# A change to a kernel

A Trainium2 kernel in raw Bass. Each change is traced through the code before it is run; then its result is given, and at the end why.

## The inputs

The reference program's inputs, by name, type and shape:

~~~text
x: float32 [2, 256, 512]
ctx_4096: float32 [2, 512, 512]
mask_1x1xSxS2_ff0: float32 [1, 1, 256, 512]
L0_xattn_x1_scale: float32 [1]
L0_xattn_x1_zp: float32 [1]
L0_xattn_x2_scale: float32 [1]
L0_xattn_x2_zp: float32 [1]
L0_ffn_w1: int32 [5504, 64]
L0_ffn_s1: float32 [11008]
L0_ffn_w2: int32 [5504, 64]
L0_ffn_s2: float32 [11008]
L0_ffn_w3: int32 [5504, 64]
L0_ffn_s3: float32 [11008]
L1_xattn_q_proj_w: float32 [4096, 512]
L1_xattn_k_proj_w: float32 [1024, 512]
L1_xattn_v_proj_w: float32 [1024, 512]
L1_xattn_o_proj_w: float32 [512, 4096]
L1_xattn_q_norm_w: float32 [128]
L1_xattn_k_norm_w: float32 [128]
L1_ffn_gate_w: float32 [8, 512]
L1_ffn_gate_b: float32 [8]
L1_ffn_expert_w: float32 [8, 512, 512]
L1_ffn_expert_b: float32 [8, 512]
~~~

## The kernel

This version passes the check below. Parts that the changes do not touch are left out, as marked.

~~~python
from contextlib import ExitStack
import concourse.bass as bass
from concourse import mybir
ALU = mybir.AluOpType
ACT = mybir.ActivationFunctionType
AX = mybir.AxisListType
F32 = mybir.dt.float32
F16 = mybir.dt.float16
BF16 = mybir.dt.bfloat16
I32 = mybir.dt.int32
P = 128
B, S, S2, D = 2, 256, 512, 512
T = B * S // P
C = D // P
KT = S2 // P
HEADS, KV, HD = 32, 8, 128
REP = HEADS // KV
G = KV * B
QT = S // P
GROUP = 64
HIDDEN = 1376
HT = -(-HIDDEN // P)
EXPERTS = 8
EPS = 1e-5
Q_BANKS = [0, 1, 4, 5]
Q_PIECES = [[0, 1], [2], [3], []]
W_SCALE = 64.0
P_SCALE = 1024.0
O_SCALE = 16.0
ROUND = 12582912.0
MID = 128.0
BIG = 3.0e38
WV, WQ, WO, WE = 4, 6, 14, 22
ITEMS = 30
ITEM = 2048
FFN_INT, FFN_SC = 1024, 1536
def kernel_program(nc, x_in, stream, nat_in, ffn_int, ffn_scale, mask_in, small_in, shift_in, ident_in, bias_in, out):
    with ExitStack() as ctx:
        def sem(name):
            return ctx.enter_context(nc.semaphore(name))
        arena = ctx.enter_context(nc.sbuf_tensor("arena", [P, 204 * 256], F32))
        def at(kib, n, dtype):
            words = n if dtype in (F32, I32) else n // 2
            a = arena[:, kib * 256:kib * 256 + words]
            return a if dtype == F32 else a.bitcast(dtype)
        x_res = at(0, T * D, F32).rearrange("p (t d) -> p t d", t=T)
# ... lines 47 to 94 left out
        def sb(name, shape, dtype):
            return ctx.enter_context(nc.sbuf_tensor(name, shape, dtype))
        ident = sb("ident", [P, P], F32)
        ident_b = sb("ident_b", [P, P], BF16)
        ones_b = sb("ones_b", [P, P], BF16)
        small = sb("small", [P, 56], F32)
        shift = sb("shift", [P, 6], I32)
        eps = sb("eps", [P, 1], F32)
        cst = sb("cst", [P, 12], F32)
# ... lines 104 to 106 left out
        ln_mv = sb("ln_mv", [P, T, 2], F32)
        ln_sd = sb("ln_sd", [P, T], F32)
        ln_r = sb("ln_r", [P, T], F32)
# ... lines 110 to 120 left out
        first = sb("first", [P, T], F32)
        onehot = sb("onehot", [P, T, EXPERTS], F32)
        onehot_s = sb("onehot_s", [P, T, EXPERTS], F32)
        bank = [ctx.enter_context(nc.psum_tensor(f"bank{i}", [P, 512], F32)) for i in range(8)]
        const_in = sem("const_in")
        x_loaded = sem("x_loaded")
# ... lines 127 to 133 left out
        cst_ready = sem("cst_ready")
# ... lines 135 to 139 left out
        ln_std = sem("ln_std")
        ln_rstd = sem("ln_rstd")
# ... lines 142 to 158 left out
        n_unit = sem("n_unit")
# ... lines 160 to 203 left out
        def wait(eng, s, count):
            if not (isinstance(count, int) and count <= 0):
                eng.wait_ge(s, count)
        def chunks(a):
            return a.rearrange("p (c n) -> p c n", c=C)
        def cut_target(item):
            if item in (0, 2):
                b = item // 2
                return cT_hi[:, :, b * S2:(b + 1) * S2], cT_lo[:, :, b * S2:(b + 1) * S2]
            return chunks(wk_hi[:, item // 2, :]), chunks(wk_lo[:, item // 2, :])
        block = ctx.enter_context(nc.Block())
        @block.sync
        def _(sp):
            def load_item(r, slot):
                sp.wait_ge(cut_lo, 2 * C if isinstance(r, int) and r < 4 else C * (r - 1))
                sp.dma_start(ring[:, slot, :], stream[r]).then_inc(ring_in[slot], 16)
            def load_ffn(j, par):
                wait(sp, w2_scaled, j - 1)
                sp.dma_start(raw_int[par], ffn_int[j]).then_inc(ffn_in[par], 16)
                sp.dma_start(raw_sc[par], ffn_scale[j]).then_inc(ffn_in[par], 16)
            for c in range(C):
                for r in range(2):
                    sp.dma_start(ring[:, r, c * 512:(c + 1) * 512],
                                 stream[r][:, c * 512:(c + 1) * 512]).then_inc(start_in[c], 16)
            sp.dma_start(x_res, x_in.rearrange("(t p) d -> p t d", p=P)).then_inc(x_loaded, 16)
            sp.dma_start(small[:], small_in).then_inc(const_in, 16)
            sp.dma_start(shift[:], shift_in).then_inc(const_in, 16)
            sp.dma_start(ident[:], ident_in).then_inc(const_in, 16)
            load_item(2, 0)
            load_item(3, 1)
            for b in range(B):
                sp.dma_start(nat[:, b, :], nat_in[b]).then_inc(nat_loaded[b], 16)
            load_ffn(0, 0)
            load_ffn(1, 1)
            for r in range(4, 8):
                load_item(r, r % 2)
            with sp.Fori(1, HT // 2) as m:
                load_ffn(2 * m, 0)
                load_ffn(2 * m + 1, 1)
            load_ffn(HT - 1, 0)
            sp.wait_ge(w2_scaled, HT - 1)
            sp.dma_start(mask, mask_in.rearrange("(q p) n -> p q n", p=P)).then_inc(mask_loaded, 16)
            with sp.Fori(4, WE // 2) as m:
                load_item(2 * m, 0)
                load_item(2 * m + 1, 1)
            sp.wait_ge(scored, 8 * G)
            sp.dma_start(bias_f, bias_in).then_inc(bias_loaded, 16)
            with sp.Fori(WE // 2, ITEMS // 2) as m:
                load_item(2 * m, 0)
                load_item(2 * m + 1, 1)
            for t in range(T):
                sp.wait_ge(e_added, T * (EXPERTS - 1) + t + 1)
                sp.dma_start(out[t * P:(t + 1) * P, :], x_res[:, t, :]).then_inc(out_stored, 16)
            sp.wait_ge(out_stored, 16 * T)
        @block.gpsimd
        def _(pool):
            steps = [0]
            def then(ins):
                steps[0] += 1
                ins.then_inc(pool_step, 1)
                pool.wait_ge(pool_step, steps[0])
            pool.wait_ge(cst_ready, 1)
            pool.wait_ge(ln_rstd, 1)
            for t in range(T):
                then(nc.gpsimd.tensor_scalar(xn[:, t, :], x_res[:, t, :], ln_mv[:, t, 0:1], ln_r[:, t:t + 1],
                                             ALU.subtract, ALU.mult))
                nc.gpsimd.tensor_scalar(xn[:, t, :], xn[:, t, :], cst[:, 0:1], small[:, 1:2],
                                        ALU.mult, ALU.add).then_inc(x_scaled, 1)
            for b in range(B):
                pool.wait_ge(nat_loaded[b], 16)
# ... lines 274 to 276 left out
            def scale_w2(j, par):
                pool.wait_ge(w2_float, j + 1)
                nc.gpsimd.tensor_tensor(w2_f[par], w2_f[par], raw_sc[par][:, 1024:1536], ALU.mult).then_inc(w2_scaled, 1)
            def scale_w13(j, par):
                pool.wait_ge(ffn_in[par], 16 * (j + 2 - par))
                pool.wait_ge(w13_float, j + 1)
                nc.gpsimd.tensor_tensor(w13_f[par], w13_f[par], raw_sc[par][:, 0:1024], ALU.mult).then_inc(
                    w13_scaled, 1)
# ... lines 285 to 295 left out
            def normalise(k, u):
                pool.wait_ge(inverted, k + 1)
                nc.gpsimd.tensor_tensor(xn[:, u % 4, :], xn[:, u % 4, :],
                                        inv_p[:, u % 4:u % 4 + 1].broadcast_to([P, S2]),
                                        ALU.mult).then_inc(p_ready, 1)
# ... lines 301 to 304 left out
        def _(act):
            def cut(r, par, target, scale, pieces=range(C)):
                for p in pieces:
                    if p == 0:
                        act.wait_ge(ring_in[par], 8 * (r - par))
                    nc.scalar.activation(target[:, p, :], chunks(ring[:, par, :])[:, p, :], ACT.Copy,
                                         scale=scale).then_inc(cut_hi, 1)
            def layer_norm_std(stage, t0, t1):
                act.wait_ge(ln_stats, T * stage + t1)
                nc.scalar.activation(ln_sd[:, t0:t1], ln_mv[:, t0:t1, 1], ACT.Sqrt, bias=eps[:]).then_inc(ln_std, 1)
            def turned_x(stage):
                for t in range(T):
                    act.wait_ge(xT_turned, T * (stage - 1) + t + 1)
                    nc.scalar.activation(xT_hi[:, :, t * P:(t + 1) * P],
                                         bank[4 + t][:].rearrange("p (c n) -> p c n", c=C),
                                         ACT.Copy).then_inc(xT_cut_hi, 1)
            def norm_square(n, par, square, source):
                act.wait_ge(n_proj, n + 1)
                wait(act, n_inv, n - 1)
                for h in range(REP):
                    nc.scalar.activation(square[:, par, h * HD:(h + 1) * HD], source[:, h * HD:(h + 1) * HD],
                                         ACT.Square, scale=1.0 / W_SCALE,
                                         accum_out=sumsq[:, par, h:h + 1]).then_inc(n_square, 1)
                act.wait_ge(n_square, REP * (n + 1))
                nc.scalar.activation(rms[:, par, :], sumsq[:, par, :], ACT.Sqrt, bias=eps[:],
                                     scale=1.0 / HD).then_inc(n_rms, 1)
            def norm_hi(n, par, target, weight):
                act.wait_ge(n_turned, n + 1)
                nc.scalar.activation(target, bank[2 + par][:].rearrange("p (h n) -> p h n", h=REP), ACT.Copy,
                                     scale=weight).then_inc(n_hi, 1)
            def first_cut(p):
                act.wait_ge(start_in[p], 32)
                for r in range(2):
                    nc.scalar.activation(cut_target(r)[0][:, p, :], chunks(ring[:, r, :])[:, p, :], ACT.Copy,
                                         scale=[1.0, W_SCALE][r]).then_inc(cut_hi, 1)
            for p in range(C):
                first_cut(p)
            act.wait_ge(cst_ready, 1)
            layer_norm_std(0, 0, T)
            def k_tail(half, i, par):
                norm_hi(8 * half + i, par, kT_hi[:, REP * half:REP * half + REP, bass.ds(i * P, P)], cst[:, 11:12])
            def k_step(half, i, par):
                norm_square(8 * half + i, par, k_square, bank[par])
                if not (isinstance(i, int) and i < 2):
                    k_tail(half, i - 2, par)
                elif half:
                    k_tail(0, 6 + i, par)
            def v_cut_piece(i):
                piece = bass.ds(i * 512, 512)
                nc.scalar.activation(wv_flat[0][:, piece], ring_flat[:, piece], ACT.Copy,
                                     scale=W_SCALE).then_inc(cut_hi, 1)
            for i in range(4):
                k_step(0, i, i % 2)
                if i in (0, 2):
                    r = 2 + i // 2
                    cut(r, r % 2, cut_target(r)[0], [1.0, W_SCALE][r % 2])
            with act.Fori(2, 4) as m:
                for u in range(2):
                    k_step(0, 2 * m + u, u)
            for slot in range(2):
                act.wait_ge(ring_in[slot], 32)
            for u in range(2):
                k_step(1, u, u)
                v_cut_piece(u)
            with act.Fori(1, 4) as m:
                for u in range(2):
                    k_step(1, 2 * m + u, u)
                    v_cut_piece(2 * m + u)
            k_tail(1, 6, 0)
            k_tail(1, 7, 1)
            act.wait_ge(const_in, 48)
            nc.scalar.activation(gate_hi[:], small[:, 24:56], ACT.Copy, scale=W_SCALE).then_inc(cst_ready, 1)
            for t in range(T):
                layer_norm_std(1, t, t + 1)
            def v_step(half, i, par):
                act.wait_ge(v_proj, 8 * half + i + 1)
                nc.scalar.activation(v_hi[:, REP * half:REP * half + REP, bass.ds(i * P, P)],
                                     bank[par][:].rearrange("p (h n) -> p h n", h=REP), ACT.Copy,
                                     scale=1.0 / W_SCALE).then_inc(v_cut_hi, 1)
            def w13_floats(j, par):
                act.wait_ge(w13_nibbles, j + 1)
                wait(act, w13_cut_lo, j - 1)
                nc.scalar.activation(w13_f[par], nib[:, 0:1024], ACT.Copy).then_inc(w13_float, 1)
            def w2_floats(j, par):
                act.wait_ge(w2_nibbles, j + 1)
                wait(act, w2_cut_lo, j - 1)
                nc.scalar.activation(w2_f[par], nib[:, 1024:1536], ACT.Copy).then_inc(w2_float, 1)
            def w13_hi_part(j, par):
                act.wait_ge(w13_scaled, j + 1)
                wait(act, ab_done, j - 1)
                nc.scalar.activation(w13_hi[par], w13_f[par], ACT.Copy, scale=W_SCALE).then_inc(w13_cut_hi, 1)
            def w2_hi_part(j, par):
                act.wait_ge(w2_scaled, j + 1)
                wait(act, ffn_tile, j - 1)
                nc.scalar.activation(w2_hi[par], w2_f[par], ACT.Copy, scale=W_SCALE).then_inc(w2_cut_hi, 1)
            def weights_in(j, par):
                if not (isinstance(j, int) and not 0 <= j + 2 < HT):
                    w2_floats(j + 2, par)
                if not (isinstance(j, int) and j + 3 >= HT):
                    w13_floats(j + 3, 1 - par)
            def weights_cut(j, par):
                if not (isinstance(j, int) and not 0 <= j + 2 < HT):
                    w13_hi_part(j + 2, par)
                if not (isinstance(j, int) and not 0 <= j + 1 < HT):
                    w2_hi_part(j + 1, 1 - par)
            with act.Fori(0, 2) as m:
                for u in range(4):
                    v_step(0, 4 * m + u, u)
            turned_x(1)
            for i in range(8):
                v_step(1, i, i % 4)
                if i % 2 == 0 and i < 6:
                    weights_in(i // 2 - 3, (i // 2 - 3) % 2)
                elif i % 2 and i < 6:
                    weights_cut(i // 2 - 3, (i // 2 - 3) % 2)
            def q_cut(kv, par, pieces=range(C)):
                if 0 in pieces and not (isinstance(kv, int) and kv < 2):
                    act.wait_ge(n_proj, 16 + 4 * kv - 4)
                cut(WQ + kv, par, chunks(wq_hi[par]), W_SCALE, pieces)
            def ffn_step(j, par):
                weights_in(j, par)
                act.wait_ge(ab_done, j + 1)
                wait(act, h_ready, j - 1)
                nc.scalar.activation(xn[:, par, :], bank[2 * par][:], ACT.Silu, scale=1.0 / W_SCALE).then_inc(silu_a, 1)
                act.wait_ge(h_ready, j + 1)
                wait(act, ffn_tile, j - 1)
                nc.scalar.activation(h_hi[par], xn[:, 2 + par, :], ACT.Copy).then_inc(h_cut_hi, 1)
                weights_cut(j, par)
            ffn_step(0, 0)
            ffn_step(1, 1)
            with act.Fori(1, 4) as m:
                ffn_step(2 * m, 0)
                ffn_step(2 * m + 1, 1)
# ... lines 438 to 441 left out
            def q_target(flat, kv, t):
                base = kv * (B * REP * S) + (t // QT) * (REP * S)
                return flat[:, bass.ds(base, REP * S)].rearrange("p (h n) -> p h n", h=REP)[
                    :, :, (t % QT) * P:(t % QT + 1) * P]
            def q_tail(kv, t):
                norm_hi(16 + 4 * kv + t, t % 2, q_target(q_hi, kv, t), cst[:, 10:11])
            def q_group(kv, par):
                for t in range(T):
                    if not (isinstance(kv, int) and kv + 1 >= KV):
                        q_cut(kv + 1, 1 - par, Q_PIECES[t])
                    norm_square(16 + 4 * kv + t, t % 2, xn[:, 2:4, :], bank[Q_BANKS[t]])
                    if t >= 2:
                        q_tail(kv, t - 2)
                    elif not (isinstance(kv, int) and kv == 0):
                        q_tail(kv - 1, T + t - 2)
# ... lines 457 to 468 left out
            def o_cut(kv, par, pieces=range(C)):
                wait(act, o_group, kv - 1)
                cut(WO + kv, par, chunks(wo_hi[par]), W_SCALE, pieces)
            def o_hi_part(m, pair):
                act.wait_ge(pv_done, m + 1)
                nc.scalar.activation(q_hi[:, bass.ds(m * 512, 512)], bank[6 + pair][:], ACT.Copy,
                                     scale=O_SCALE / P_SCALE).then_inc(o_hi, 1)
# ... lines 476 to 511 left out
            def e_cut(j, par):
                wait(act, e_unit, T * (j - 1))
                cut(WE + j, par, chunks(wq_hi[par]), W_SCALE)
# ... lines 515 to 526 left out
        def _(dve):
            steps = [0]
            def then(ins):
                steps[0] += 1
                ins.then_inc(dve_step, 1)
                dve.wait_ge(dve_step, steps[0])
            def cut(c, par, hi, lo, scale, pieces=range(C)):
                for p in pieces:
                    dve.wait_ge(cut_hi, C * c + p + 1)
                    nc.vector.scalar_tensor_tensor(lo[:, p, :], chunks(ring[:, par, :])[:, p, :], scale,
                                                   hi[:, p, :], ALU.mult, ALU.subtract).then_inc(cut_lo, 1)
            def layer_norm_stats(t):
                then(nc.vector.bn_stats(ln_st[:, t, :], x_res[:, t, :]))
                nc.vector.bn_aggr(ln_mv[:, t, :], ln_st[:, t, :]).then_inc(ln_stats, 1)
            def layer_norm_out(stage, t):
                dve.wait_ge(ln_std, 1 + T * (stage - 1) + t + 1)
                then(nc.vector.reciprocal(ln_r[:, t:t + 1], ln_sd[:, t:t + 1]))
                nc.vector.tensor_scalar(xn[:, t, :], x_res[:, t, :], ln_mv[:, t, 0:1], ln_r[:, t:t + 1],
                                        ALU.subtract, ALU.mult).then_inc(xn_ready, 1)
            def turned_x(stage):
                for t in range(T):
                    dve.wait_ge(xT_cut_hi, T * (stage - 1) + t + 1)
                    nc.vector.tensor_tensor(xT_lo[:, :, t * P:(t + 1) * P],
                                            bank[4 + t][:].rearrange("p (c n) -> p c n", c=C),
                                            xT_hi[:, :, t * P:(t + 1) * P], ALU.subtract).then_inc(xT_cut_lo, 1)
            def norm_scale(n, par, unit, source):
                dve.wait_ge(n_rms, n + 1)
                nc.vector.reciprocal(inv_rms[:, par, :], rms[:, par, :]).then_inc(n_inv, 1)
                dve.wait_ge(n_inv, n + 1)
                wait(dve, n_turned, n - 1)
                nc.vector.scalar_tensor_tensor(
                    unit[:, par, :].rearrange("p (h n) -> p h n", h=REP),
                    source[:].rearrange("p (h n) -> p h n", h=REP), 1.0 / W_SCALE,
                    inv_rms[:, par, :].unsqueeze(2).broadcast_to([P, REP, HD]), ALU.mult,
                    ALU.mult).then_inc(n_unit, 1)
            def norm_lo(n, par, hi, lo, weight):
                dve.wait_ge(n_hi, n + 1)
                nc.vector.scalar_tensor_tensor(lo, bank[2 + par][:].rearrange("p (h n) -> p h n", h=REP), weight,
                                               hi, ALU.mult, ALU.subtract).then_inc(n_lo, 1)
            nc.vector.memset(ones_b[:], 1.0)
            nc.vector.memset(eps[:], EPS)
            for p in range(C):
                for r in range(2):
                    hi, lo = cut_target(r)
                    dve.wait_ge(cut_hi, 2 * p + r + 1)
                    nc.vector.scalar_tensor_tensor(lo[:, p, :], chunks(ring[:, r, :])[:, p, :], [1.0, W_SCALE][r],
                                                   hi[:, p, :], ALU.mult, ALU.subtract).then_inc(cut_lo, 1)
            dve.wait_ge(const_in, 48)
            nc.vector.tensor_copy(ident_b[:], ident[:])
            then(nc.vector.reciprocal(cst[:, 0:1], small[:, 0:1]))
            nc.vector.reciprocal(cst[:, 1:2], small[:, 2:3])
            nc.vector.tensor_tensor(cst[:, 2:3], small[:, 0:1], small[:, 2:3], ALU.mult)
            nc.vector.tensor_scalar(cst[:, 3:4], small[:, 1:2], -1.0, MID, ALU.mult, ALU.add)
            then(nc.vector.tensor_scalar(cst[:, 4:5], small[:, 3:4], -1.0, MID, ALU.mult, ALU.add))
            then(nc.vector.tensor_tensor(cst[:, 5:6], cst[:, 3:4], cst[:, 4:5], ALU.mult))
            then(nc.vector.tensor_scalar(cst[:, 5:6], cst[:, 5:6], float(S2), None, ALU.mult))
            nc.vector.tensor_scalar(cst[:, 10:12], small[:, 4:6], float(HD) ** -0.25, None,
                                    ALU.mult).then_inc(cst_ready, 1)
            dve.wait_ge(x_loaded, 16)
            for t in range(T):
                layer_norm_stats(t)
            dve.wait_ge(ln_std, 1)
            then(nc.vector.reciprocal(ln_r[:], ln_sd[:]))
            then(nc.vector.tensor_tensor(first[:], ln_r[:], ln_r[:], ALU.mult))
            then(nc.vector.scalar_tensor_tensor(first[:], ln_mv[:, :, 1], eps[:], first[:], ALU.add, ALU.mult))
            then(nc.vector.tensor_scalar(first[:], first[:], -0.5, 1.5, ALU.mult, ALU.add))
            nc.vector.tensor_tensor(ln_r[:], ln_r[:], first[:], ALU.mult).then_inc(ln_rstd, 1)
            def k_tail(half, i, par):
                hs = slice(REP * half, REP * half + REP)
                norm_lo(8 * half + i, par, kT_hi[:, hs, bass.ds(i * P, P)], kT_lo[:, hs, bass.ds(i * P, P)],
                        cst[:, 11:12])
            def k_step(half, i, par):
                norm_scale(8 * half + i, par, k_unit, bank[par])
                if not (isinstance(i, int) and i < 2):
                    k_tail(half, i - 2, par)
                elif half:
                    k_tail(0, 6 + i, par)
            def v_cut_piece(i):
                piece = bass.ds(i * 512, 512)
                dve.wait_ge(cut_hi, C * WV + i + 1)
                nc.vector.scalar_tensor_tensor(wv_flat[1][:, piece], ring_flat[:, piece], W_SCALE,
                                               wv_flat[0][:, piece], ALU.mult, ALU.subtract).then_inc(cut_lo, 1)
            def quantise_tokens(t):
                dve.wait_ge(x_scaled, t + 1)
                then(nc.vector.tensor_scalar(xn[:, t, :], xn[:, t, :], 255.0, 0.0, ALU.min, ALU.max))
                then(nc.vector.tensor_scalar(q1[:, t, :], xn[:, t, :], ROUND, ROUND + MID, ALU.add,
                                             ALU.subtract))
                nc.vector.tensor_reduce(row_sum[:, t:t + 1], q1[:, t, :], AX.X, ALU.add).then_inc(q1_ready, 1)
            def quantise_context(b):
                dve.wait_ge(nat_scaled, b + 1)
                nc.vector.tensor_scalar(q2[:, b, :, :], chunks(nat[:, b, :]), ROUND, ROUND + MID,
                                        ALU.add, ALU.subtract).then_inc(q2_ready, 1)
            def turned_q1(t):
                dve.wait_ge(q1_turned, t + 1)
                nc.vector.tensor_copy(q1T[:, :, t * P:(t + 1) * P],
                                      bank[6 + t % 2][:].bitcast(BF16)[:, 0:KT * P].rearrange(
                                          "p (k n) -> p k n", k=KT)).then_inc(q1T_ready, 1)
            for i in range(4):
                k_step(0, i, i % 2)
                if i in (0, 2):
                    r = 2 + i // 2
                    hi, lo = cut_target(r)
                    cut(r, r % 2, hi, lo, [1.0, W_SCALE][r % 2])
            for i in range(4, 8):
                k_step(0, i, i % 2)
                quantise_tokens(i - 4)
            for u in range(2):
                k_step(1, u, u)
                v_cut_piece(u)
            with dve.Fori(1, 3) as m:
                for u in range(2):
                    k_step(1, 2 * m + u, u)
                    v_cut_piece(2 * m + u)
# ... lines 640 to 648 left out
            turned_q1(3)
            then(nc.vector.tensor_scalar(row_term[:], row_sum[:], cst[:, 4:5], cst[:, 5:6], ALU.mult, ALU.add))
            for b in range(B):
                dve.wait_ge(col_sum, b + 1)
                then(nc.vector.tensor_scalar(col_term[:, b, :], bank[4 + b][:], cst[:, 3:4], None, ALU.mult))
            for t in range(T + 1):
                if t < T:
# ... lines 656 to 664 left out
                if t:
                    layer_norm_out(1, t - 1)
            def v_step(half, i, par):
                hs = slice(REP * half, REP * half + REP)
                dve.wait_ge(v_cut_hi, 8 * half + i + 1)
                nc.vector.scalar_tensor_tensor(v_lo[:, hs, bass.ds(i * P, P)],
                                               bank[par][:].rearrange("p (h n) -> p h n", h=REP), 1.0 / W_SCALE,
                                               v_hi[:, hs, bass.ds(i * P, P)], ALU.mult,
                                               ALU.subtract).then_inc(v_cut_lo, 1)
            def unpack_w13(j, par):
                dve.wait_ge(ffn_in[par], 16 * (j + 2 - par))
                wait(dve, w13_float, j)
                words = raw_int[par][:, 0:512].rearrange("p (m h) -> p m h", m=4)
                out13 = nib[:, 0:1024].rearrange("p (m b h) -> p m b h", m=4, b=2)
                for b in range(2):
                    ins = nc.vector.tensor_scalar(out13[:, :, b, :], words, shift[:, 4 + b:5 + b], 28,
                                                  ALU.logical_shift_left, ALU.arith_shift_right)
                ins.then_inc(w13_nibbles, 1)
            def unpack_w2(j, par):
                wait(dve, w2_float, j)
                out2 = nib[:, 1024:1536].rearrange("p (q r) -> p q r", r=4)
                for r in range(4):
                    ins = nc.vector.tensor_scalar(out2[:, :, r], raw_int[par][:, 512 + 128 * r:640 + 128 * r],
                                                  shift[:, r:r + 1], 28, ALU.logical_shift_left,
                                                  ALU.arith_shift_right)
                ins.then_inc(w2_nibbles, 1)
            def w13_lo_part(j, par):
                dve.wait_ge(w13_cut_hi, j + 1)
                nc.vector.scalar_tensor_tensor(w13_lo[par], w13_f[par], W_SCALE, w13_hi[par], ALU.mult,
                                               ALU.subtract).then_inc(w13_cut_lo, 1)
            def w2_lo_part(j, par):
                dve.wait_ge(w2_cut_hi, j + 1)
                nc.vector.scalar_tensor_tensor(w2_lo[par], w2_f[par], W_SCALE, w2_hi[par], ALU.mult,
                                               ALU.subtract).then_inc(w2_cut_lo, 1)
            def weights_in(j, par):
                if not (isinstance(j, int) and not 0 <= j + 2 < HT):
                    unpack_w2(j + 2, par)
                if not (isinstance(j, int) and j + 3 >= HT):
                    unpack_w13(j + 3, 1 - par)
            def weights_cut(j, par):
                if not (isinstance(j, int) and not 0 <= j + 2 < HT):
                    w13_lo_part(j + 2, par)
                if not (isinstance(j, int) and not 0 <= j + 1 < HT):
                    w2_lo_part(j + 1, 1 - par)
            with dve.Fori(0, 2) as m:
                for u in range(4):
                    v_step(0, 4 * m + u, u)
            turned_x(1)
            for i in range(8):
                v_step(1, i, i % 4)
                if i % 2 == 0 and i < 6:
                    weights_in(i // 2 - 3, (i // 2 - 3) % 2)
                elif i % 2 and i < 6:
                    weights_cut(i // 2 - 3, (i // 2 - 3) % 2)
            def q_cut(kv, par, pieces=range(C)):
                cut(WQ + kv, par, chunks(wq_hi[par]), chunks(wq_lo[par]), W_SCALE, pieces)
            def ffn_step(j, par):
                weights_in(j, par)
                dve.wait_ge(silu_a, j + 1)
                wait(dve, h_cut_lo, j - 1)
                nc.vector.scalar_tensor_tensor(xn[:, 2 + par, :], xn[:, par, :], 1.0 / W_SCALE,
                                               bank[2 * par + 1][:], ALU.mult, ALU.mult).then_inc(h_ready, 1)
                dve.wait_ge(h_cut_hi, j + 1)
                nc.vector.tensor_tensor(h_lo[par], xn[:, 2 + par, :], h_hi[par], ALU.subtract).then_inc(h_cut_lo, 1)
                weights_cut(j, par)
            ffn_step(0, 0)
            ffn_step(1, 1)
            with dve.Fori(1, 4) as m:
                ffn_step(2 * m, 0)
                ffn_step(2 * m + 1, 1)
# ... lines 735 to 738 left out
            def residual(stage, done, per, banks, scale):
                for t in range(T + 1):
                    if t < T:
                        dve.wait_ge(done, per + t)
                        then(nc.vector.scalar_tensor_tensor(x_res[:, t, :], banks[t][:], scale, x_res[:, t, :],
                                                            ALU.mult, ALU.add))
                        layer_norm_stats(t)
                    if t:
                        layer_norm_out(stage, t - 1)
            residual(2, ffn_out, 1, bank[4:8], 1.0 / W_SCALE)
            def q_target(flat, kv, t):
                base = kv * (B * REP * S) + (t // QT) * (REP * S)
                return flat[:, bass.ds(base, REP * S)].rearrange("p (h n) -> p h n", h=REP)[
                    :, :, (t % QT) * P:(t % QT + 1) * P]
            def q_tail(kv, t):
                norm_lo(16 + 4 * kv + t, t % 2, q_target(q_hi, kv, t), q_target(q_lo, kv, t), cst[:, 10:11])
            def q_group(kv, par):
                for t in range(T):
                    if not (isinstance(kv, int) and kv + 1 >= KV):
                        q_cut(kv + 1, 1 - par, Q_PIECES[t])
                    norm_scale(16 + 4 * kv + t, t % 2, xn[:, 0:2, :], bank[Q_BANKS[t]])
                    if t >= 2:
                        q_tail(kv, t - 2)
                    elif not (isinstance(kv, int) and kv == 0):
                        q_tail(kv - 1, T + t - 2)
# ... lines 764 to 773 left out
            def o_cut(kv, par, pieces=range(C)):
                cut(WO + kv, par, chunks(wo_hi[par]), chunks(wo_lo[par]), W_SCALE, pieces)
            def o_lo_part(m, pair):
                dve.wait_ge(o_hi, m + 1)
                nc.vector.scalar_tensor_tensor(q_lo[:, bass.ds(m * 512, 512)], bank[6 + pair][:],
                                               O_SCALE / P_SCALE, q_hi[:, bass.ds(m * 512, 512)], ALU.mult,
                                               ALU.subtract).then_inc(o_lo, 1)
            def attend(g, u):
                k = 8 * g + u
                first, last = isinstance(g, int) and g == 0, isinstance(g, int) and g == G
                if not (first and u < 2) and not (last and u > 1):
                    dve.wait_ge(exped, k - 1)
                    v = (u + 2) % 4
                    nc.vector.reciprocal(inv_p[:, v:v + 1], psum_p[:, v:v + 1]).then_inc(inverted, 1)
                if not last:
                    dve.wait_ge(scored, k + 1)
# ... lines 790 to 801 left out
                if not last:
                    nc.vector.tensor_tensor_reduce(xn[:, u % 4, :], bank[u % 4][:], mask[:, u % 2, :], -1.0, BIG,
                                                   ALU.add, ALU.min, nmax[:, u % 4:u % 4 + 1]).then_inc(masked, 1)
                if u == 1 and not (isinstance(g, int) and g < 2):
                    o_lo_part(2 * g - 3, 1)
# ... lines 807 to 822 left out
            def e_cut(j, par):
                cut(WE + j, par, chunks(wq_hi[par]), chunks(wq_lo[par]), W_SCALE)
# ... lines 825 to 828 left out
            e_cut(1, 1)
            dve.wait_ge(cst_ready, 2)
            then(nc.vector.scalar_tensor_tensor(gate_lo[:], small[:, 24:56], W_SCALE, gate_hi[:], ALU.mult,
                                                ALU.subtract))
# ... lines 833 to 856 left out
            for t in range(T):
                dve.wait_ge(bias_out, t + 1)
                nc.vector.scalar_tensor_tensor(x_res[:, t, :], bank[2 + t % 2][:], 1.0 / W_SCALE,
                                               x_res[:, t, :], ALU.mult, ALU.add).then_inc(bias_added, 1)
            dve.wait_ge(bias_added, T)
            def expert(j, following=None):
                for t in range(T):
                    if t == 1 and following is not None:
                        e_cut(*following)
                    dve.wait_ge(e_unit, T * j + t + 1)
                    wait(dve, e_added, T * (j - 1) + t + 1)
                    nc.vector.scalar_tensor_tensor(x_res[:, t, :], bank[4 + t][:], onehot_s[:, t, bass.ds(j, 1)],
                                                   x_res[:, t, :], ALU.mult, ALU.add).then_inc(e_added, 1)
            expert(0)
            with dve.Fori(1, EXPERTS // 2) as m:
# ... lines 872 to 875 left out
        def _(pe):
            def three(out_ap, pairs, start=True, stop=True):
                n = 0
                for (w_hi, w_lo), (m_hi, m_lo) in pairs:
                    for w, m in ((w_hi, m_hi), (w_hi, m_lo), (w_lo, m_hi)):
                        mm = nc.tensor.matmul(out_ap, w, m, start=start and n == 0,
                                              stop=stop and n == 3 * len(pairs) - 1, skip_group_check=True)
                        n += 1
                return mm
            def turn_x(stage):
                for t in range(T):
                    pe.wait_ge(xn_ready, T * (stage - 1) + t + 1)
                    for c in range(C):
                        mm = nc.tensor.transpose(bank[4 + t][:, c * P:(c + 1) * P], xn[:, t, c * P:(c + 1) * P],
                                                 ident[:])
                    mm.then_inc(xT_turned, 1)
            def norm_turn(n, par, unit):
                pe.wait_ge(n_unit, n + 1)
                wait(pe, n_lo, n - 1)
                for h in range(REP):
                    mm = nc.tensor.transpose(bank[2 + par][:, h * HD:(h + 1) * HD],
                                             unit[:, par, h * HD:(h + 1) * HD], ident[:])
                mm.then_inc(n_turned, 1)
            def kv_project(i, par, half, w_hi, w_lo):
                tile = bass.ds(i * P, P)
                return three(bank[par][:], [((cT_hi[:, c, tile], cT_lo[:, c, tile]),
                                             (w_hi[:, half, c * 512:(c + 1) * 512],
                                              w_lo[:, half, c * 512:(c + 1) * 512])) for c in range(C)])
            def k_step(half, i, par):
                n = 8 * half + i
                wait(pe, n_unit, n - 1)
                if isinstance(n, int) and n == 0:
                    for c in range(C):
                        pe.wait_ge(cut_lo, 2 * (c + 1))
                        mm = three(bank[0][:], [((cT_hi[:, c, 0:P], cT_lo[:, c, 0:P]),
                                                 (wk_hi[:, 0, c * 512:(c + 1) * 512],
                                                  wk_lo[:, 0, c * 512:(c + 1) * 512]))],
                                   start=(c == 0), stop=(c == C - 1))
                    mm.then_inc(n_proj, 1)
                else:
                    kv_project(i, par, half, wk_hi, wk_lo).then_inc(n_proj, 1)
                if not (isinstance(n, int) and n < 2):
                    norm_turn(n - 2, par, k_unit)
            for i in range(4):
                k_step(0, i, i % 2)
            pe.wait_ge(cut_lo, C * 3)
            with pe.Fori(2, 4) as m:
                for u in range(2):
                    k_step(0, 2 * m + u, u)
            pe.wait_ge(cut_lo, C * 4)
            with pe.Fori(0, 4) as m:
                for u in range(2):
                    k_step(1, 2 * m + u, u)
            norm_turn(14, 0, k_unit)
            def turn_q1(t):
                pe.wait_ge(q1_ready, t + 1)
                wait(pe, q1T_ready, t - 1)
                for c in range(KT):
                    mm = nc.tensor.transpose(bank[6 + t % 2][:].bitcast(BF16)[:, c * P:(c + 1) * P],
                                             q1[:, t, c * P:(c + 1) * P], ident_b[:])
                mm.then_inc(q1_turned, 1)
            turn_q1(0)
# ... lines 938 to 948 left out
            for t in range(T):
# ... lines 950 to 953 left out
                mm.then_inc(cross_done, 1)
            def v_step(half, i, par):
                n = 8 * half + i
                wait(pe, v_cut_lo, n - 3)
                kv_project(i, par, half, wv_hi, wv_lo).then_inc(v_proj, 1)
# ... lines 959 to 968 left out
            def ffn_ab(j, par):
                pe.wait_ge(w13_cut_lo, j + 1)
                wait(pe, h_ready, j - 1)
                for mat in range(2):
                    mm = three(bank[2 * par + mat][:],
                               [((w13_hi[par][:, (4 * mat + c) * P:(4 * mat + c + 1) * P],
                                  w13_lo[par][:, (4 * mat + c) * P:(4 * mat + c + 1) * P]),
                                 (xT_hi[:, c, :], xT_lo[:, c, :])) for c in range(C)])
                mm.then_inc(ab_done, 1)
            def ffn_down(j, par, start=False, stop=False):
                pe.wait_ge(h_cut_lo, j + 1)
                pe.wait_ge(w2_cut_lo, j + 1)
                for t in range(T):
                    tok = slice(t * P, (t + 1) * P)
                    mm = three(bank[4 + t][:], [((h_hi[par][:, tok], h_lo[par][:, tok]), (w2_hi[par], w2_lo[par]))],
                               start=start, stop=stop)
                    if stop:
                        mm.then_inc(ffn_out, 1)
                if not stop:
                    mm.then_inc(ffn_tile, 1)
# ... lines 989 to 1003 left out
            def q_group(kv, par):
                pe.wait_ge(cut_lo, C * (WQ + kv + 1))
                for t in range(T):
                    n = 16 + 4 * kv + t
                    wait(pe, n_unit, n - 3)
                    tok = slice(t * P, (t + 1) * P)
                    three(bank[Q_BANKS[t]][:], [((xT_hi[:, c, tok], xT_lo[:, c, tok]),
                                            (wq_hi[par][:, c * 512:(c + 1) * 512],
                                             wq_lo[par][:, c * 512:(c + 1) * 512])) for c in range(C)]
                          ).then_inc(n_proj, 1)
                    if not (isinstance(n, int) and n < 18):
                        norm_turn(n - 2, t % 2, xn[:, 0:2, :])
# ... lines 1016 to 1023 left out
            def attend(g, u):
                k = 8 * g + u
                first, last = isinstance(g, int) and g == 0, isinstance(g, int) and g == G
                if not last:
# ... lines 1028 to 1030 left out
                    three(bank[u % 4][:], [((q_hi[:, bass.ds(off, P)], q_lo[:, bass.ds(off, P)]),
                                            (kT_flat[0][:, bass.ds(g * S2, S2)],
                                             kT_flat[1][:, bass.ds(g * S2, S2)]))]).then_inc(scored, 1)
                if not first:
                    pair, c = u // 4, u % 4
# ... lines 1036 to 1091 left out
            def expert(j, par):
                pe.wait_ge(cut_lo, C * (WE + j + 1))
                for t in range(T):
                    wait(pe, e_added, T * (j - 1) + t + 1)
                    tok = slice(t * P, (t + 1) * P)
                    three(bank[4 + t][:], [((xT_hi[:, c, tok], xT_lo[:, c, tok]),
                                            (wq_hi[par][:, c * 512:(c + 1) * 512],
                                             wq_lo[par][:, c * 512:(c + 1) * 512])) for c in range(C)]
                          ).then_inc(e_unit, 1)
# ... lines 1101 to 1116 left out
def hidden_tiles(a):
    import numpy as np
    pad = np.zeros((HT * P - a.shape[0],) + a.shape[1:], a.dtype)
    return np.concatenate([a, pad]).reshape((HT, P) + a.shape[1:])
def kernel(**inputs):
# ... lines 1122 to 1128 left out
    def item(rows):
        return rows.reshape(C, P, 512).transpose(1, 0, 2).reshape(P, ITEM)
# ... lines 1131 to 1137 left out
    def words(w):
        w = w.reshape(HIDDEN, 2, 2, GROUP)
        return hidden_tiles(w).transpose(0, 3, 4, 2, 1).reshape(HT, P, 2 * P)
    def scales(s):
        s = s.reshape(HIDDEN, 2, 2, 2)
        s = np.repeat(hidden_tiles(s).transpose(0, 3, 2, 4, 1), GROUP, axis=1)
        return s.reshape(HT, P, 4 * P)
# ... lines 1145 to 1153 left out
    small = np.zeros((P, 56), np.float32)
# ... lines 1155 to 1167 left out
    args = [nc.dram_tensor(f"in_{k}", v.shape, mb.dt.from_np(v.dtype), kind="ExternalInput").ap()
            for k, v in arrays.items()]
    out = nc.dram_tensor("out", (B * S, D), mb.dt.float32, kind="ExternalOutput").ap()
# ... lines 1171 to 1174 left out
~~~

## The check

Each version is built for the chip and then run in the instruction-level simulator with its race detector on. The run must end, and the outputs must be finite and agree with the reference within bounds. A version can fail by a data race, a semaphore race, a deadlock, NaN or inf, wrong values, a read of memory that it has not written, or a refusal by the build. The simulator fills memory that was never written with NaN and refuses most reads of bytes that still belong to an earlier tile.

## Change 1, to the kernel above

~~~diff
--- before.py
+++ after.py
@@ -225,10 +225,10 @@
                 for r in range(2):
                     sp.dma_start(ring[:, r, c * 512:(c + 1) * 512],
                                  stream[r][:, c * 512:(c + 1) * 512]).then_inc(start_in[c], 16)
-            sp.dma_start(x_res, x_in.rearrange("(t p) d -> p t d", p=P)).then_inc(x_loaded, 16)
             sp.dma_start(small[:], small_in).then_inc(const_in, 16)
             sp.dma_start(shift[:], shift_in).then_inc(const_in, 16)
             sp.dma_start(ident[:], ident_in).then_inc(const_in, 16)
+            sp.dma_start(x_res, x_in.rearrange("(t p) d -> p t d", p=P)).then_inc(x_loaded, 16)
             load_item(2, 0)
             load_item(3, 1)
             for b in range(B):
@@ -339,8 +339,6 @@
                                          scale=[1.0, W_SCALE][r]).then_inc(cut_hi, 1)
             for p in range(C):
                 first_cut(p)
-            act.wait_ge(cst_ready, 1)
-            layer_norm_std(0, 0, T)
             def k_tail(half, i, par):
                 norm_hi(8 * half + i, par, kT_hi[:, REP * half:REP * half + REP, bass.ds(i * P, P)], cst[:, 11:12])
             def k_step(half, i, par):
@@ -355,8 +353,11 @@
                                      scale=W_SCALE).then_inc(cut_hi, 1)
             for i in range(4):
                 k_step(0, i, i % 2)
-                if i in (0, 2):
-                    r = 2 + i // 2
+                if i == 1:
+                    act.wait_ge(cst_ready, 1)
+                    layer_norm_std(0, 0, T)
+                if i in (1, 2):
+                    r = 1 + i
                     cut(r, r % 2, cut_target(r)[0], [1.0, W_SCALE][r % 2])
             with act.Fori(2, 4) as m:
                 for u in range(2):
@@ -407,16 +408,17 @@
                     w13_hi_part(j + 2, par)
                 if not (isinstance(j, int) and not 0 <= j + 1 < HT):
                     w2_hi_part(j + 1, 1 - par)
-            with act.Fori(0, 2) as m:
-                for u in range(4):
-                    v_step(0, 4 * m + u, u)
+            for i in range(8):
+                v_step(0, i, i % 4)
+                if i == 3:
+                    weights_in(-3, 1)
             turned_x(1)
             for i in range(8):
                 v_step(1, i, i % 4)
-                if i % 2 == 0 and i < 6:
-                    weights_in(i // 2 - 3, (i // 2 - 3) % 2)
-                elif i % 2 and i < 6:
-                    weights_cut(i // 2 - 3, (i // 2 - 3) % 2)
+                if i in (0, 3):
+                    weights_in(i // 3 - 2, i // 3)
+                if i in (2, 5):
+                    weights_cut(i // 3 - 2, i // 3)
             def q_cut(kv, par, pieces=range(C)):
                 if 0 in pieces and not (isinstance(kv, int) and kv < 2):
                     act.wait_ge(n_proj, 16 + 4 * kv - 4)
@@ -571,26 +573,6 @@
                     dve.wait_ge(cut_hi, 2 * p + r + 1)
                     nc.vector.scalar_tensor_tensor(lo[:, p, :], chunks(ring[:, r, :])[:, p, :], [1.0, W_SCALE][r],
                                                    hi[:, p, :], ALU.mult, ALU.subtract).then_inc(cut_lo, 1)
-            dve.wait_ge(const_in, 48)
-            nc.vector.tensor_copy(ident_b[:], ident[:])
-            then(nc.vector.reciprocal(cst[:, 0:1], small[:, 0:1]))
-            nc.vector.reciprocal(cst[:, 1:2], small[:, 2:3])
-            nc.vector.tensor_tensor(cst[:, 2:3], small[:, 0:1], small[:, 2:3], ALU.mult)
-            nc.vector.tensor_scalar(cst[:, 3:4], small[:, 1:2], -1.0, MID, ALU.mult, ALU.add)
-            then(nc.vector.tensor_scalar(cst[:, 4:5], small[:, 3:4], -1.0, MID, ALU.mult, ALU.add))
-            then(nc.vector.tensor_tensor(cst[:, 5:6], cst[:, 3:4], cst[:, 4:5], ALU.mult))
-            then(nc.vector.tensor_scalar(cst[:, 5:6], cst[:, 5:6], float(S2), None, ALU.mult))
-            nc.vector.tensor_scalar(cst[:, 10:12], small[:, 4:6], float(HD) ** -0.25, None,
-                                    ALU.mult).then_inc(cst_ready, 1)
-            dve.wait_ge(x_loaded, 16)
-            for t in range(T):
-                layer_norm_stats(t)
-            dve.wait_ge(ln_std, 1)
-            then(nc.vector.reciprocal(ln_r[:], ln_sd[:]))
-            then(nc.vector.tensor_tensor(first[:], ln_r[:], ln_r[:], ALU.mult))
-            then(nc.vector.scalar_tensor_tensor(first[:], ln_mv[:, :, 1], eps[:], first[:], ALU.add, ALU.mult))
-            then(nc.vector.tensor_scalar(first[:], first[:], -0.5, 1.5, ALU.mult, ALU.add))
-            nc.vector.tensor_tensor(ln_r[:], ln_r[:], first[:], ALU.mult).then_inc(ln_rstd, 1)
             def k_tail(half, i, par):
                 hs = slice(REP * half, REP * half + REP)
                 norm_lo(8 * half + i, par, kT_hi[:, hs, bass.ds(i * P, P)], kT_lo[:, hs, bass.ds(i * P, P)],
@@ -621,10 +603,36 @@
                 nc.vector.tensor_copy(q1T[:, :, t * P:(t + 1) * P],
                                       bank[6 + t % 2][:].bitcast(BF16)[:, 0:KT * P].rearrange(
                                           "p (k n) -> p k n", k=KT)).then_inc(q1T_ready, 1)
+            def constants_and_stats():
+                dve.wait_ge(const_in, 48)
+                nc.vector.tensor_copy(ident_b[:], ident[:])
+                then(nc.vector.reciprocal(cst[:, 0:1], small[:, 0:1]))
+                nc.vector.reciprocal(cst[:, 1:2], small[:, 2:3])
+                nc.vector.tensor_tensor(cst[:, 2:3], small[:, 0:1], small[:, 2:3], ALU.mult)
+                nc.vector.tensor_scalar(cst[:, 3:4], small[:, 1:2], -1.0, MID, ALU.mult, ALU.add)
+                then(nc.vector.tensor_scalar(cst[:, 4:5], small[:, 3:4], -1.0, MID, ALU.mult, ALU.add))
+                then(nc.vector.tensor_tensor(cst[:, 5:6], cst[:, 3:4], cst[:, 4:5], ALU.mult))
+                then(nc.vector.tensor_scalar(cst[:, 5:6], cst[:, 5:6], float(S2), None, ALU.mult))
+                nc.vector.tensor_scalar(cst[:, 10:12], small[:, 4:6], float(HD) ** -0.25, None,
+                                        ALU.mult).then_inc(cst_ready, 1)
+                dve.wait_ge(x_loaded, 16)
+                for t in range(T):
+                    layer_norm_stats(t)
+            def first_rstd():
+                dve.wait_ge(ln_std, 1)
+                then(nc.vector.reciprocal(ln_r[:], ln_sd[:]))
+                then(nc.vector.tensor_tensor(first[:], ln_r[:], ln_r[:], ALU.mult))
+                then(nc.vector.scalar_tensor_tensor(first[:], ln_mv[:, :, 1], eps[:], first[:], ALU.add, ALU.mult))
+                then(nc.vector.tensor_scalar(first[:], first[:], -0.5, 1.5, ALU.mult, ALU.add))
+                nc.vector.tensor_tensor(ln_r[:], ln_r[:], first[:], ALU.mult).then_inc(ln_rstd, 1)
             for i in range(4):
                 k_step(0, i, i % 2)
-                if i in (0, 2):
-                    r = 2 + i // 2
+                if i == 0:
+                    constants_and_stats()
+                if i == 1:
+                    first_rstd()
+                if i in (1, 2):
+                    r = 1 + i
                     hi, lo = cut_target(r)
                     cut(r, r % 2, hi, lo, [1.0, W_SCALE][r % 2])
             for i in range(4, 8):
@@ -706,16 +714,17 @@
                     w13_lo_part(j + 2, par)
                 if not (isinstance(j, int) and not 0 <= j + 1 < HT):
                     w2_lo_part(j + 1, 1 - par)
-            with dve.Fori(0, 2) as m:
-                for u in range(4):
-                    v_step(0, 4 * m + u, u)
+            for i in range(8):
+                v_step(0, i, i % 4)
+                if i == 3:
+                    weights_in(-3, 1)
             turned_x(1)
             for i in range(8):
                 v_step(1, i, i % 4)
-                if i % 2 == 0 and i < 6:
-                    weights_in(i // 2 - 3, (i // 2 - 3) % 2)
-                elif i % 2 and i < 6:
-                    weights_cut(i // 2 - 3, (i // 2 - 3) % 2)
+                if i in (0, 3):
+                    weights_in(i // 3 - 2, i // 3)
+                if i in (2, 5):
+                    weights_cut(i // 3 - 2, i // 3)
             def q_cut(kv, par, pieces=range(C)):
                 cut(WQ + kv, par, chunks(wq_hi[par]), chunks(wq_lo[par]), W_SCALE, pieces)
             def ffn_step(j, par):
@@ -917,6 +926,8 @@
                 if not (isinstance(n, int) and n < 2):
                     norm_turn(n - 2, par, k_unit)
             for i in range(4):
+                if i == 2:
+                    pe.wait_ge(const_in, 48)
                 k_step(0, i, i % 2)
             pe.wait_ge(cut_lo, C * 3)
             with pe.Fori(2, 4) as m:
~~~

### Trace

1. The diff, hunk by hunk.
   - SP: the `x_res` load (`x_loaded`) moves behind the three `const_in` loads.
   - ACT: `wait_ge(cst_ready, 1)` and `layer_norm_std(0, 0, T)` move from before the K steps to after `k_step(0, 1, 1)`. Item 2 is cut after i=1 instead of i=0; item 3 stays at i=2.
   - ACT V phase: `Fori(0, 2)` is unrolled. `weights_in(-3, 1)` goes after `v_step(0, 3)`, and the half 1 weight steps move to i=0, 2, 3, 5.
   - DVE: the constants, statistics and rstd block becomes two functions, called after k_step 0 and k_step 1. Item 2 is cut after i=1.
   - DVE V phase: the same re-placing as on ACT (`nib`, `w13_lo`, `w2_lo`, their semaphores).
   - PE: `pe.wait_ge(const_in, 48)` before `k_step(0, 2, 0)`.

2. SP order. `const_in` still receives 3 x 16 = 48, and every printed wait on it asks for 48. The Trainium skill's DMA page says that only the full count shows that all data has landed, and 48 is the full sum. `x_loaded` has one DMA and a wait for 16. `load_item(2, 0)` and `load_item(3, 1)` wait for `cut_lo` 8, which comes from the opening cuts. None of these waits depends on the moved DMA.

3. ACT reads `eps` earlier. Who orders the `memset(eps[:], EPS)`? The Sqrt of `norm_square(0)` now runs before any `cst_ready` wait. The memset precedes the eight opening `scalar_tensor_tensor(...).then_inc(cut_lo, 1)` on the DVE queue. PE waits for `cut_lo` 2, 4, 6, 8 in `k_step(0, 0)`, then increments `n_proj`, and ACT waits for `n_proj` 1. The Trainium skill's PSUM page gives VectorE's queue as strict FIFO, and an increment attached to an engine instruction fires on completion. The memset is followed by eight instructions, each behind a `cut_hi` wait, and the last one's completion is what PE waits for. The chain memset, `cut_lo` 8, `n_proj` 1, Sqrt closes this.

4. `ident` on PE. DVE's `norm_scale(0)` now runs before DVE's `const_in` wait, so `n_unit` 1 no longer implies that `ident` has landed. The first transpose that reads `ident[:]` is `norm_turn(n - 2, ...)` at n=2. The new `if i == 2: pe.wait_ge(const_in, 48)` stands before `k_step(0, 2, 0)`. Steps 0 and 1 make no transpose because of `n < 2`. Closed. `ident_b` is first used in `turn_q1(0)`, behind `q1_ready` 1, which DVE gives long after its copy.

5. `cst[:, 11:12]` on ACT and DVE. The first `k_tail` is at i=2 on both. ACT passed `cst_ready` 1 after i=1. DVE wrote `cst[:, 10:12]` in `constants_and_stats()` after i=0, passed several `then` waits on later instructions, and then waits for `n_hi` 1 from ACT, which itself follows `cst_ready`. Closed.

6. Does the new interleaving make a cycle?
   - PE: n=0 needs `cut_lo` 8 and gives `n_proj` 1. n=1 has no effective `n_unit` wait and gives `n_proj` 2. Then comes the `const_in` wait, which only DMAs satisfy.
   - ACT: `norm_square(0)` gives `n_rms` 1, and `norm_square(1)` needs `n_proj` 2 and gives `n_rms` 2. Only then does ACT wait for `cst_ready` 1.
   - DVE: `norm_scale(0)` needs `n_rms` 1; constants give `cst_ready` 1; statistics give `ln_stats` 4; `norm_scale(1)` needs `n_rms` 2, already given.
   - ACT: `layer_norm_std(0, 0, T)` needs `ln_stats` 0+4 and gives `ln_std` 1. DVE's `first_rstd()` needs 1.
   - ACT cut of item 2: `ring_in[0]` 8*(2-0)=16. DVE cut: `cut_hi` 9 to 12.
   - n=2: PE needs `n_unit` 1, projects, then turns 0. ACT needs `n_proj` 3, `n_inv` 1 and `n_turned` 1. DVE needs `n_rms` 3 and `n_turned` 1.
   
   Every wait is met by something earlier, so there is no cycle.

7. Item indices. `r = 1 + i` gives 2 at i=1 and 3 at i=2, with slots 0 and 1 and targets `cT` of b=1 and `wk` half 1, as before. PE asks for `cut_lo` 12 before tile 4 (8+4) and 16 before half 1. `load_item(4)` waits for 4*3=12 and `load_item(5)` for 16, so neither slot is refilled before both cuts have read it.

8. Bank 0 reuse. PE's project of n=2 waits for `n_unit` 1. DVE's read of bank 0 is complete then, and DVE had waited for `n_rms` 1, behind ACT's four Square reads. Bank 1 goes the same way with `n_unit` 2. Moving constants between the two adds no PSUM access.

9. Pool. It waits for `cst_ready` 1 and `ln_rstd` 1, and DVE gives the latter after `x_loaded` 16 and the new ln_r. `quantise_tokens(0)` still follows `k_step(0, 4)` with `x_scaled` 1. Pool needs nothing later from DVE for it.

10. V-phase weights, arguments. Old calls: in(-3,1), an empty cut(-3), in(-2,0), cut(-2,0), in(-1,1), cut(-1,1). New: in(-3,1) in half 0; i=0 gives (-2, 0), i=2 gives cut (0-2, 0) = (-2, 0), i=3 gives in (-1, 1), i=5 gives cut (-1, 1). Sequence and parities are the same and none is lost.

11. Their waits.
    - in(-3): DVE unpacks w13 item 0 with `ffn_in[0]` 16*2=32, the two DMAs of `load_ffn(0, 0)`, issued without a wait. ACT waits for `w13_nibbles` 1.
    - in(-2): `unpack_w13(1, 1)` waits for `w13_float` 1, given by ACT in half 0, and `ffn_in[1]` 32.
    - cut(-2): ACT waits for `w13_scaled` 1 from Pool, which needs `w13_float` 1.
    - in(-1): `unpack_w13(2, 0)` waits for `ffn_in[0]` 64, so SP needs `w2_scaled` 1, so Pool needs `w2_float` 1 from ACT at i=0. SP's earlier `load_item(7)` needs `cut_lo` 24, reached when items 4 and 5 are cut. `w13_floats(2, 0)` waits for `w13_cut_lo` 1, given by DVE at i=2, one step earlier.
    - cut(-1): `w13_scaled` 2 and `w2_scaled` 1, both behind floats already issued.
    
    PE's V steps wait only for `v_cut_lo` n-3, and DVE's V steps precede each weight step. No cycle is visible.

12. Could `nib`, `w13_f[0]` or `w13_hi[0]` share arena bytes with something still live in half 0? The layout (lines 47 to 94) is left out. By order: `v_step(0, 3)` on DVE needs `v_cut_hi` 4, hence `v_proj` 4, and PE issues that after its cross phase; the skill has matmuls complete in program order. So K, `q1`, `q1T` and `q2` reads on PE are over. Between the old and new place only `turned_x(1)`, half 0 tiles and `v_step(1, 0)` lie. They use `xn`, `xT`, `wv`, `cT` and `v`, which are used again beside FFN weights or V half 1. Apart from half 0 of `wv`, nothing printed dies only in that gap.

13. Unrolling half 0. `i % 4` gives banks 0 to 3 twice, as u did. Counts `8 * half + i` are 0 to 7. Operands, shapes and engines are unchanged, and all moved instructions were legal forms in their old place.

14. Weighing. The riskiest new accesses are ACT's early read of `eps` and PE's read of `ident` without DVE's old cover. They are closed by the `cut_lo` / `n_proj` chain and by the new `pe.wait_ge(const_in, 48)`. The remaining doubt is the unseen arena layout for the earlier `weights_in(-3, 1)`, where the order argument leaves little room. The forecast is a pass.

Verdict before the run: it passes the check (chance of passing: 90 in 100).

### Result

The version passed the check.

## Why change 1 passed

A near version failed with a data race:

~~~text
RaceCondition: Single-core race (core 0)
READ(ident) without proper synchronization with prior op WRITE(ident) that updates const_in to 48, but this READ only waited on const_in >= 0. The prior op is SDMA packets on HWDGE queue of SP (qSPDynamicHW) engines 0,1,2,3,4,5,6,7,8,9,10,11,12,13,14,15 (#10 on engine 0).
Prior Instruction I-62 :  SP DMACopy out=[dt.float32@ident_set:[[128, 128], [1, 128]]] in=[dt.float32@in_ident_set:[[128, 128], [1, 128]]] queue=qSPDynamicHW mode=Copy oob_is_err=True cce_op=AluOpType.bypass single_packet=False ant_dge_precooked=True  update:S[const_in]+=16
[cut]
~~~

From that version to this one:

~~~diff
--- before.py
+++ after.py
@@ -927,4 +927,6 @@
                     norm_turn(n - 2, par, k_unit)
             for i in range(4):
+                if i == 2:
+                    pe.wait_ge(const_in, 48)
                 k_step(0, i, i % 2)
             pe.wait_ge(cut_lo, C * 3)
~~~

The easiest thing to break is the landing of `ident` before PE's first transpose. In the old kernel DVE ran `dve.wait_ge(const_in, 48)` ahead of every `norm_scale`, so PE's `pe.wait_ge(n_unit, n + 1)` covered the load as well. The change moves that wait into `constants_and_stats()`, called after `k_step(0, 0, 0)`. `n_unit` 1 is now given by a `norm_scale(0, ...)` that never waited for `const_in`, and `norm_turn(0, ...)`, run from PE's `k_step` at n=2, reads `ident[:]` behind that count alone.

The added `pe.wait_ge(const_in, 48)` at `i == 2` stands before this read. PE's steps 0 and 1 make no transpose, because of `n < 2`.

The near version differs only by that wait. Its message reports a READ of `ident` against the SP DMA that brings `const_in` to 48, with the read having waited only for `const_in >= 0`. It does not print the reader; PE's transpose in `norm_turn` is likely, since the DVE copy of `ident` waits for 48 itself. The deciding rule comes from the message and from the Trainium skill's DMA page: only the full semaphore count shows that the data has landed. Three loads of 16 make 48.

The trace in hindsight. The forecast was right. Step 4 decided it: it saw that `n_unit` 1 no longer covers `ident`, and closed the read with the new PE wait, which is the line that the near version lacks. Step 3's chain for `eps` (memset, `cut_lo` 8, `n_proj` 1) recounts correctly, as do the weight counts in step 11. Step 12 rested on an arena layout that is left out; the simulator's pass settles its doubt about the earlier `weights_in(-3, 1)` for the checker, and a chip was not run.

To carry over. When a block that holds a DMA wait is moved later on one engine, list every other engine that relied on that wait through a semaphore chain, and check that each first read of the loaded bytes still has the full count in front of it.
